# A change to a kernel

A Trainium2 kernel in raw Bass. Each change is traced through the code before it is run; then its result is given, and at the end why.

## The inputs

From the reference program:

~~~python
kernel_name = 'mk_sandwich_d1_jaxref_r4_c8e2fa'
_drawn_inputs = setup_inputs
def setup_inputs(seed: int=0):
    np.random.seed(seed)
    _w = jnp.asarray
    def _L0_attn_setup():
        import jax, jax.numpy as jnp
        import numpy as np
        B, N, D = (2, 512, 256)
        H = 16
        HD = D // H
        ROPE_BASE = 10000.0
        def _rotate_half(t):
            t = t.reshape(*t.shape[:-1], -1, 2)
            x1, x2 = (t[..., 0], t[..., 1])
            return jnp.stack((-x2, x1), axis=-1).reshape(*t.shape[:-2], -1)
        def _apply_rope(t, cos, sin):
            return t * cos + _rotate_half(t) * sin
        key = jax.random.key(seed)
        ks = jax.random.split(key, 5)
        s = 0.02
        return {'x': jax.random.normal(ks[0], (B, N, D), dtype=jnp.float32), 'qkv_w': jax.random.normal(ks[1], (3 * D, D), dtype=jnp.float32) * s, 'qkv_b': jax.random.normal(ks[2], (3 * D,), dtype=jnp.float32) * s, 'proj_w': jax.random.normal(ks[3], (D, D), dtype=jnp.float32) * s, 'proj_b': jax.random.normal(ks[4], (D,), dtype=jnp.float32) * s}
    _L0_attn_in = _L0_attn_setup()
    def _L0_ffn_setup():
        import jax, jax.numpy as jnp
        import numpy as np
        D_MODEL, D_FF, RANK = (256, 1024, 64)
        B, S = (4, 1024)
        key = jax.random.key(seed)
        ks = jax.random.split(key, 7)
        return {'x': jax.random.normal(ks[0], (B, S, D_MODEL), dtype=jnp.float32), 'U1': jax.random.normal(ks[1], (D_MODEL, RANK), dtype=jnp.float32) * 0.02, 'V1': jax.random.normal(ks[2], (RANK, D_FF), dtype=jnp.float32) * 0.02, 'b1': jnp.zeros((D_FF,), dtype=jnp.float32), 'U2': jax.random.normal(ks[3], (D_FF, RANK), dtype=jnp.float32) * 0.02, 'V2': jax.random.normal(ks[4], (RANK, D_MODEL), dtype=jnp.float32) * 0.02, 'b2': jnp.zeros((D_MODEL,), dtype=jnp.float32)}
    _L0_ffn_in = _L0_ffn_setup()
    _d = {'L0_attn_x': _L0_attn_in['x'], 'L0_attn_qkv_w': _L0_attn_in['qkv_w'], 'L0_attn_qkv_b': _L0_attn_in['qkv_b'], 'L0_attn_proj_w': _L0_attn_in['proj_w'], 'L0_attn_proj_b': _L0_attn_in['proj_b'], 'L0_ffn_U1': _L0_ffn_in['U1'], 'L0_ffn_V1': _L0_ffn_in['V1'], 'L0_ffn_b1': _L0_ffn_in['b1'], 'L0_ffn_U2': _L0_ffn_in['U2'], 'L0_ffn_V2': _L0_ffn_in['V2'], 'L0_ffn_b2': _L0_ffn_in['b2']}
    _x0 = _d['L0_attn_x']
    _d['L0_attn_x'] = jax.random.normal(jax.random.fold_in(jax.random.key(seed), 1), (8, 1024, 256), dtype=_x0.dtype)
    del _x0
    return _d
def setup_inputs(seed=0):
    import zlib
    import numpy as np
    out = dict(_drawn_inputs(seed))
    spreads = {'L0_ffn_b1': (0.0, 0.1), 'L0_ffn_b2': (0.0, 0.1)}
    factors = {'L0_ffn_U1': 3.368, 'L0_ffn_V1': 3.797}
    for name, (base, spread) in spreads.items():
        noise = np.random.default_rng([zlib.crc32(name.encode()), seed]).standard_normal(out[name].shape)
        drawn = base * np.exp(spread * noise) if base else spread * noise
        out[name] = jnp.asarray(drawn.astype(out[name].dtype))
    for name, factor in factors.items():
        out[name] = (out[name] * factor).astype(out[name].dtype)
    return out
~~~

## The kernel

This version passes the check below. Parts that the changes do not touch are left out, as marked.

~~~python
import numpy as np
import concourse.bass as bass
from concourse import mybir
from contextlib import ExitStack
class Sig:
    def __init__(self, handle):
        self.h, self.n = handle, 0
    def now(self):
        return self, self.n
class Line:
    def __init__(self):
        self.steps, self.seen = [], {}
    def wait(self, *events):
        for e in events:
            if e is None:
                continue
            sig, value = e
            if value > self.seen.get(id(sig), 0):
                self.seen[id(sig)] = value
                self.steps.append((None, sig, value))
    def do(self, fn, sig=None, inc=1):
        self.steps.append((fn, sig, inc))
        if sig is None:
            return None
        sig.n += inc
        return sig, sig.n
    def run(self, eng):
        for fn, sig, value in self.steps:
            if fn is None:
                eng.wait_ge(sig.h, value)
            else:
                ins = fn(eng)
                if sig is not None:
                    ins.then_inc(sig.h, value)
def block_kernel(nc, x, w_qkv, b_qk, b_v, w_proj, b_proj, u1, v1, b1, u2, v2, b2,
                 tab_cos, tab_sin, tri, eye, out):
    fp32, bf16, fp32r = mybir.dt.float32, mybir.dt.bfloat16, mybir.dt.float32r
    ALU, ACT, AX = mybir.AluOpType, mybir.ActivationFunctionType, mybir.AxisListType
    NB, NT, D, FF, RK = 8, 1024, 256, 1024, 64
    NG = 4 * NB
    TERMS_Q, TERMS_K = (0, 0, 0, 1, 1, 2), (0, 1, 2, 0, 1, 0)
    EPS = 1e-5
    SLOTS = 12
    LAG = 3
    LEAD = 15
    LOAD = 21
    WIDTHS = [(0, 0), (0, 1), (0, 2), (0, 3)] + [(1, j) for j in range(8)]
    MAXES = [(3, 0), (2, 0), (1, 0), (0, 0), (4, 0), (5, 0), (6, 0), (7, 0), (7, 1), (6, 1), (5, 1), (4, 1)]
    split = nc.dram_tensor("split_parts", (2, 3, 2, 16, 16, NT), bf16, kind="Internal").ap()
    mid = nc.dram_tensor("block_mid", (NB * NT, D), fp32, kind="Internal").ap()
# ... lines 51 to 53 left out
    with ExitStack() as ctx:
        def sem(name):
            return Sig(ctx.enter_context(nc.semaphore(name)))
        with ExitStack() as mem:
            def sb(name, shape, dt=fp32):
                return mem.enter_context(nc.sbuf_tensor(name, shape, dt))
            X = [sb(f"X{i}", [128, 8, D]) for i in range(3)]
            XH = sb("XH", [128, 4, D])
            XT = sb("XT", [128, 2, NT])
            EO = sb("EO", [128, 4, 512])
            TA = sb("TA", [128, 2, 512])
            TB = sb("TB", [128, 2, 512])
            PARTS = sb("PARTS", [128, 3, 4, 512], bf16)
            QK = [sb(f"QK{i}", [99, 2, 4, NT], bf16) for i in range(3)]
            V = [sb(f"V{i}", [128, 8, 16, 17]) for i in range(2)]
            PB = [sb(f"PB{i}", [128, 4, 512]) for i in range(4)]
            OT = [sb(f"OT{i}", [128, 512]) for i in range(2)]
            AT = sb("AT", [128, 8, D])
            ATT = sb("ATT", [128, 2, 512])
            Y = sb("Y", [128, 4, D])
            WQ = sb("WQ", [128, 2, 768])
            WP = sb("WP", [128, 2, D])
            BQ = sb("BQ", [128, 4])
            BQS = sb("BQS", [128, 4])
            BV = sb("BV", [128, D])
            BP = sb("BP", [128, D])
            COS = sb("COS", [128, NT])
            SIN = sb("SIN", [128, NT])
            TRI = sb("TRI", [128, 512])
            IDF = sb("IDF", [128, 128])
            IDB = sb("IDB", [128, 128], bf16)
            HALF = sb("HALF", [128, 4])
            ST = sb("ST", [128, 4, 6])
            MV = sb("MV", [128, 4, 2])
            VE = sb("VE", [128, 4])
            RS = sb("RS", [128, 4])
            NM = sb("NM", [128, 4])
            ST2 = sb("ST2", [128, 4, 6])
            MV2 = sb("MV2", [128, 4, 2])
            VE2 = sb("VE2", [128, 4])
            RS2 = sb("RS2", [128, 4])
            NM2 = sb("NM2", [128, 4])
            RC = sb("RC", [128, 4, 4])
            M = [sb(f"M{i}", [128, 4, 8]) for i in range(2)]
            MB = [sb(f"MB{i}", [128, 4, 4]) for i in range(2)]
            NR = sb("NR", [128, 32])
            NS = [sb(f"NS{i}", [128, 96], bf16) for i in range(2)]
            NSROW = [sb(f"NSROW{i}", [96, 128], bf16) for i in range(2)]
            MX = [mem.enter_context(nc.psum_tensor(f"MX{i}", [128, 512], fp32)) for i in range(3)]
            SS = [mem.enter_context(nc.psum_tensor(f"SS{i}", [128, 512], fp32)) for i in range(3)]
            PV = mem.enter_context(nc.psum_tensor("PV", [128, 512], fp32))
            MI = mem.enter_context(nc.psum_tensor("MI", [128, 512], fp32))
            pe, dve, act, pool, sp = (Line() for _ in range(5))
            s_wt = sem("s_weights")
            s_x = [sem(f"s_x{i}") for i in range(3)]
            s_cst = sem("s_consts")
            s_pv0 = sem("s_pv_zero")
            s_ln = sem("s_ln")
            s_pow = sem("s_pow")
            s_xh = sem("s_xhat")
            s_mi = sem("s_misc_pe")
            s_mia = sem("s_misc_act")
            s_miv = sem("s_misc_dve")
            s_rope = sem("s_rope")
            s_cast = sem("s_cast")
# ... lines 119 to 121 left out
            s_mx = sem("s_max_pe")
            s_mv = sem("s_max_dve")
            s_mc = sem("s_max_chain")
            s_st = sem("s_score_pe")
            s_ex = sem("s_exp")
            s_sel = sem("s_select")
            s_pv = sem("s_pv")
            s_ot = sem("s_out_copy")
            s_y = sem("s_y")
            s_pw2 = sem("s_pow2")
            s_res = sem("s_residual")
            s_mid = sem("s_mid")
            def dma(dst, src, sig):
                return sp.do(lambda e: e.dma_start(dst, src), sig, 16)
            dma(X[0][:, :, :], x_rows[0], s_x[0])
            for dst, src in ((IDF[:, :], eye), (WQ[:, :, :], w_qkv.rearrange("(k p) n -> p k n", p=128)),
                             (BQ[:, :], b_qk), (COS[:, :], tab_cos), (SIN[:, :], tab_sin),
                             (BV[:, :], b_v.partition_broadcast(128)), (TRI[:, :], tri),
                             (WP[:, :, :], w_proj.rearrange("(k p) n -> p k n", p=128)),
                             (BP[:, :], b_proj.partition_broadcast(128))):
                ev_w = dma(dst, src, s_wt)
            dma(X[1][:, :, :], x_rows[1], s_x[1])
            dve.do(lambda e: e.memset(HALF[:, :], -0.5), s_cst)
            for q in QK:
                dve.do(lambda e, q=q: e.memset(q[96:99, 1, :, :], 1.0), s_cst)
            for v in V:
                dve.do(lambda e, v=v: e.memset(v[:, :, :, 16:17], 1.0), s_cst)
            dve.do(lambda e: e.memset(PV[:, :], 0.0), s_pv0)
            dve.wait(ev_w)
            dve.do(lambda e: e.tensor_copy(IDB[:, :], IDF[:, :]), s_cst)
            dve.do(lambda e: e.tensor_scalar(BQS[:, 0:2], BQ[:, 0:2], 0.25, None, ALU.mult), s_cst)
            dve.do(lambda e: e.tensor_copy(BQS[:, 2:4], BQ[:, 2:4]), s_cst)
            ev_c = s_cst.now()
            for line in (pe, act, pool, sp):
                line.wait(ev_w, ev_c)
            ev = {"misc": None, "mx": [None] * 3, "pb": [None] * 4, "pair": 0}
            def normed(line_sig, stat, mv, ve, rs, nm, s_pw, src, sig):
                for j in range(4):
                    e1 = dve.do(lambda e, j=j: e.bn_stats(stat[:, j, :], src(j)), sig)
                dve.wait(e1)
                for j in range(4):
                    e1 = dve.do(lambda e, j=j: e.bn_aggr(mv[:, j, :], stat[:, j, :]), sig)
                dve.wait(e1)
                e2 = dve.do(lambda e: e.tensor_scalar(ve[:, :], mv[:, :, 1], EPS, None, ALU.add), sig)
                pool.wait(e2)
                return pool.do(lambda e: e.tensor_tensor(rs[:, :], ve[:, :], HALF[:, :], ALU.pow), s_pw)
            v_done = {}
            part_done = {}
            load_done = {}
            xt_free = {}
            def prep(b):
                xb = X[b % 3]
                cell = {}
                def ln(c):
                    def start():
                        dve.wait(cell["x"])
                        cell["pow"] = normed(None, ST, MV, VE, RS, NM, s_pow, lambda j: xb[:, 4 * c + j, :], s_ln)
                    def rest():
                        dve.wait(cell["pow"], cell.get("xh_free"))
                        e1 = dve.do(lambda e: e.scalar_tensor_tensor(
                            out=NM[:, :], in0=MV[:, :, 0], scalar=-1.0, in1=RS[:, :],
                            op0=ALU.mult, op1=ALU.mult), s_ln)
                        dve.wait(e1)
                        for j in range(4):
                            cell["xh"] = dve.do(lambda e, j=j: e.tensor_scalar(
                                XH[:, j, :], xb[:, 4 * c + j, :], RS[:, j:j + 1], NM[:, j:j + 1],
                                ALU.mult, ALU.add), s_xh)
                    return (start, None), (rest, None)
                def xt(c, k):
                    def start():
                        pe.wait(cell["xh"], ev["misc"])
                        for j in range(4):
                            fn = (lambda e, j=j: e.transpose(MI[:, 128 * j:128 * j + 128],
                                                             XH[:, j, 128 * k:128 * k + 128], IDF[:, :]))
                            cell["xh_free"] = pe.do(fn, s_mi if j == 3 else None)
                    def finish():
                        act.wait(cell["xh_free"], v_done.get(b - 1))
                        ev["misc"] = cell["xt", c] = act.do(lambda e: e.activation(
                            XT[:, k, 512 * c:512 * c + 512], MI[:, :], ACT.Copy), s_mia)
                    return start, finish
                def qk(c, m):
                    def start():
                        pe.wait(cell["xt", c], ev["misc"])
                        for k in range(2):
                            fn = (lambda e, k=k: e.matmul(
                                MI[:, :], WQ[:, k, 128 * m:128 * m + 128], XT[:, k, 512 * c:512 * c + 512],
                                start=(k == 0), stop=(k == 1)))
                            cell["qk"] = pe.do(fn, s_mi if k == 1 else None)
                    def finish():
                        act.wait(cell["qk"], ev.get(("eo", m // 2)))
                        ev["misc"] = cell["eo", m] = act.do(lambda e: e.activation(
                            EO[:, m, :], MI[:, :], ACT.Identity, bias=BQS[:, m:m + 1],
                            scale=0.25 if m < 2 else 1.0), s_mia)
                    return start, finish
                def bc(tab, c):
                    return tab[:, 512 * c:512 * c + 512].unsqueeze(1).to_broadcast([128, 2, 512])
                def rope(c, p, n):
                    pair = EO[:, 2 * p:2 * p + 2, :]
                    def start():
                        if n == 0:
                            pool.wait(cell["eo", 2 * p], cell["eo", 2 * p + 1], ev.get("rope"))
                            cell["r"] = pool.do(lambda e: e.tensor_tensor(TA[:, :, :], pair, bc(COS, c), ALU.mult), s_rope)
                        elif n == 1:
                            cell["r"] = pool.do(lambda e: e.tensor_tensor(TB[:, :, :], pair, bc(SIN, c), ALU.mult), s_rope)
                        elif n == 2:
                            pool.wait(cell["r"])
                            pool.do(lambda e: e.tensor_tensor(EO[:, 2 * p, :], TA[:, 0, :], TB[:, 1, :], ALU.subtract), s_rope)
                            ev["rope"] = cell["rr", p] = pool.do(lambda e: e.tensor_tensor(
                                EO[:, 2 * p + 1, :], TA[:, 1, :], TB[:, 0, :], ALU.add), s_rope)
                    return start, None
                def parts(c, p, n):
                    pair = EO[:, 2 * p:2 * p + 2, :]
                    def part(s):
                        return PARTS[:, s, 2 * p:2 * p + 2, :]
                    def start():
                        if n == 0:
                            dve.wait(cell["rr", p], ev.get(("parts", p)))
                            cell["c", p] = dve.do(lambda e: e.tensor_copy(part(0), pair), s_cast)
                        elif n == 1:
                            pool.wait(cell["c", p])
                            cell["c", p] = pool.do(lambda e: e.tensor_tensor(pair, pair, part(0), ALU.subtract), s_rope)
                        elif n == 2:
                            dve.wait(cell["c", p])
                            cell["c", p] = dve.do(lambda e: e.tensor_copy(part(1), pair), s_cast)
                        elif n == 3:
                            pool.wait(cell["c", p])
                            ev["eo", p] = cell["c", p] = pool.do(
                                lambda e: e.tensor_tensor(part(2), pair, part(1), ALU.subtract), s_rope)
                        else:
                            sp.wait(cell["c", p], load_done.get(4 * (b - 2) + 3), ev.get(("parts", p)))
                            for s in range(3):
                                for a in range(2):
                                    dst = split[b % 2, s, p, :, 8 * a:8 * a + 8, 512 * c:512 * c + 512]
                                    ev["parts", p] = part_done[b, p, c] = dma(
                                        dst.rearrange("h f t -> h f t"), PARTS[:, s, 2 * p + a, :], s_out[p])
                    return start, None
                def values(j0):
                    def start():
                        pe.wait(cell["xt", 0], cell["xt", 1], ev["misc"])
                        for j in (j0, j0 + 1):
                            for k in range(2):
                                fn = (lambda e, j=j, k=k: e.matmul(
                                    MI[:, 256 * (j - j0):256 * (j - j0) + 256], XT[:, k, 128 * j:128 * j + 128],
                                    WQ[:, k, 512:768], start=(k == 0), stop=(k == 1)))
                                cell["v"] = pe.do(fn, s_mi if (j, k) == (j0 + 1, 1) else None)
                        if j0 == 6:
                            v_done[b] = cell["v"]
                    def finish():
                        dve.wait(cell["v"], ev.get(("pv", b - 2)))
                        for j in (j0, j0 + 1):
                            ev["misc"] = ev["v", b] = dve.do(lambda e, j=j: e.tensor_tensor(
                                V[b % 2][:, j, :, 0:16],
                                MI[:, 256 * (j - j0):256 * (j - j0) + 256].rearrange("p (h d) -> p h d", h=16),
                                BV[:, :].rearrange("p (h d) -> p h d", h=16), ALU.add), s_miv)
                    return start, finish
                def load():
                    if b >= 2:
                        sp.wait(ev.get(("res", b - 3)))
                        dma(xb[:, :, :], x_rows[b], s_x[b % 3])
                    cell["x"] = s_x[b % 3].now()
                idle = (lambda: None, None)
                l0, l1 = ln(0), ln(1)
                units = [l0[0], idle, l0[1], idle, xt(0, 0), xt(0, 1), l1[0]]
                for c in range(2):
                    units += [qk(c, 0), qk(c, 1), rope(c, 0, 0), qk(c, 2), rope(c, 0, 1), qk(c, 3), rope(c, 0, 2)]
                    units += ([l1[1]] if c == 0 else []) + [rope(c, 1, n) for n in range(3)]
                    for n in range(5):
                        if n == 0 and c == 0:
                            units += [parts(c, 0, n), xt(1, 0), parts(c, 1, n), xt(1, 1)]
                        else:
                            units += [parts(c, 0, n), parts(c, 1, n)]
                return (load, None), units, [values(j) for j in (0, 2, 4, 6)]
            def load_group(g):
# ... lines 295 to 297 left out
                r = QK[slot]
                def rows(which, row, s0, n, same):
                    src = split[b % 2, s0, which, h0:h0 + 4, :, :].rearrange("h f t -> f h t")
                    for i in range(n):
                        if not same:
                            src = split[b % 2, s0 + i, which, h0:h0 + 4, :, :].rearrange("h f t -> f h t")
                        dma(r[row + 16 * i:row + 16 * i + 16, which, :, :], src, s_ld[slot])
                for t in range(6):
                    rows(0, 16 * t, TERMS_Q[t], 1, True)
                    rows(1, 16 * t, TERMS_K[t], 1, True)
                load_done[g] = s_ld[slot].now()
            max_ev = {}
            shift_done = {}
            def max_piece(g, s, h):
                t, part = MAXES[s]
                r = QK[g % 3]
                i = (48 * g + 4 * s + h) % 3
                k0 = 512 * part if t >= 4 else 0
                n = 512 if (t >= 4 and part == 0) else 128 * (t % 4 + 1)
                diag = t < 4 or part == 1
                pe.wait(load_done[g], ev["mx"][i])
                e1 = pe.do(lambda e: e.matmul(MX[i][:, 0:n], r[0:96, 0, h, 128 * t:128 * t + 128],
                                              r[0:96, 1, h, k0:k0 + n], start=True, stop=True), s_mx)
                dve.wait(e1, ev.get(("chain", g - 2)))
                acc = MB[g % 2][:, h, t - 4:t - 3] if part else M[g % 2][:, h, t:t + 1]
                if diag:
                    ev["mx"][i] = max_ev[g] = dve.do(lambda e: e.tensor_tensor_reduce(
                        MX[i][:, 0:n], MX[i][:, 0:n], TRI[:, 512 - n:512], 1.0, -3.0e38, ALU.add, ALU.max, acc), s_mv)
                else:
                    ev["mx"][i] = max_ev[g] = dve.do(lambda e: e.tensor_reduce(acc, MX[i][:, 0:n], AX.X, ALU.max), s_mv)
            def chain(g):
                m, mb, ns, row = M[g % 2], MB[g % 2], NS[g % 2], NSROW[g % 2]
                cell = {}
                flat = m[:, :, :].rearrange("p h t -> p (h t)")
                def start():
                    dve.wait(max_ev[g], ev.get(("ns", g - 2)))
                    e1 = dve.do(lambda e: e.tensor_tensor(m[:, :, 4:8], m[:, :, 4:8], mb[:, :, :], ALU.max), s_mc)
                    dve.wait(e1)
                    e1 = dve.do(lambda e: e.tensor_scalar(ns[:, 0:32], flat, -1.0, None, ALU.mult), s_mc)
                    dve.wait(e1)
                    e1 = ev["chain", g] = dve.do(lambda e: e.scalar_tensor_tensor(
                        out=NR[:, :], in0=flat, scalar=-1.0, in1=ns[:, 0:32], op0=ALU.mult, op1=ALU.subtract), s_mc)
                    dve.wait(e1)
                    e1 = dve.do(lambda e: e.tensor_copy(ns[:, 32:64], NR[:, :]), s_mc)
                    dve.wait(e1)
                    cell["ns"] = dve.do(lambda e: e.tensor_tensor(ns[:, 64:96], NR[:, :], ns[:, 32:64], ALU.subtract), s_mc)
                def turn():
                    pe.wait(cell["ns"], ev["misc"])
                    cell["t"] = ev["ns", g] = pe.do(lambda e: e.transpose(
                        MI[0:96, 0:64].bitcast(bf16), ns[:, :], IDB[:, :]), s_mi)
                def finish():
                    dve.wait(cell["t"], shift_done.get(g - 2))
                    ev["misc"] = e1 = dve.do(lambda e: e.tensor_copy(row[:, :], MI[0:96, 0:64].bitcast(bf16)), s_miv)
                    sp.wait(e1, ev.get(("qk", g - 3)))
                    for s in range(3):
                        shift_done[g] = dma(QK[g % 3][96 + s:97 + s, 0, :, :].rearrange("a h (t p) -> a (h t) p", p=128),
                                            row[32 * s:32 * s + 32, :], s_sh[g % 3])
                return (start, None), (turn, finish)
            st_count = [0]
            def score(g, s, h):
                c, j = WIDTHS[s]
                r, off = QK[g % 3], max(0, 128 * (j - 4 * c))
                w = 512 - off
                i = st_count[0] % 3
                st_count[0] += 1
                buf = PB[(SLOTS * g + s) % 4]
                pe.wait(shift_done[g], load_done[g], ev.get(("ss", i)))
                e1 = pe.do(lambda e: e.matmul(
                    SS[i][:, 0:w], r[0:99, 1, h, 128 * j:128 * j + 128],
                    r[0:99, 0, h, 512 * c + off:512 * c + 512], start=True, stop=True), s_st)
                if s == SLOTS - 1:
                    ev["qk", g] = e1
                act.wait(e1, ev["pb"][(SLOTS * g + s) % 4])
                ev["ss", i] = e2 = act.do(lambda e: e.activation(
                    buf[:, h, 0:w], SS[i][:, 0:w], ACT.Exp), s_ex)
                ev["p", g, s] = e2
                if h == 3 and j >= 4 * c:
                    pool.wait(e2)
                    ev["p", g, s] = pool.do(lambda e: e.affine_select(
                        buf[:, :, 0:128], buf[:, :, 0:128], pattern=[[0, 4], [1, 128]], base=0,
                        channel_multiplier=-1, compare_op=ALU.is_ge, fill=0.0), s_sel)
            ot_count = [0]
            def product(g, s):
# ... lines 381 to 386 left out
                for h in range(4):
                    e1 = pe.do(lambda e, h=h: e.matmul(
                        PV[32 * h:32 * h + 17, off:512], V[b % 2][:, j, 4 * (g % 4) + h, :], buf[:, h, 0:w],
                        start=(j == 0), stop=(j == 4 * c + 3)), s_pv if h == 3 else None)
                ev["pb"][k] = e1
                if s == SLOTS - 1 and g % 4 == 3:
                    ev["pv", b] = e1
                if j == 4 * c + 3:
                    o = OT[ot_count[0] % 2]
                    n = ot_count[0]
                    ot_count[0] += 1
                    act.wait(e1, ev.get(("ot", n - 2)))
                    e2 = ev["pvbank"] = act.do(lambda e: e.activation(o[:, :], PV[:, :], ACT.Copy), s_ot)
                    def start():
                        pe.wait(e2, ev["misc"])
                        for q in range(4):
                            ev["ot", n] = pe.do(lambda e, q=q: e.transpose(
                                MI[:, 128 * q:128 * q + 128], o[:, 128 * q:128 * q + 128], IDF[:, :]),
                                s_mi if q == 3 else None)
                    def finish():
                        v4 = MI[:, :].rearrange("p (q h d) -> p q h d", q=4, h=4)
                        dve.wait(ev["ot", n], ev.get(("att", c)))
                        e3 = dve.do(lambda e: e.reciprocal(RC[:, :, :].unsqueeze(3), v4[:, :, :, 16:17]), s_y)
                        dve.wait(e3)
                        h0 = 64 * (g % 4)
                        ev["misc"] = ev["at", b, c] = dve.do(lambda e: e.tensor_tensor(
                            AT[:, 4 * c:4 * c + 4, h0:h0 + 64].rearrange("p q (h d) -> p q h d", h=4),
                            v4[:, :, :, 0:16], RC[:, :, :].unsqueeze(3).to_broadcast([128, 4, 4, 16]), ALU.mult), s_y)
                    return start, finish
                return None
            def post(b, c):
                cell = {}
                def turn(k):
                    def start():
                        pe.wait(ev["at", b, c], ev["misc"])
                        for q in range(4):
                            cell["t"] = pe.do(lambda e, q=q: e.transpose(
                                MI[:, 128 * q:128 * q + 128], AT[:, 4 * c + q, 128 * k:128 * k + 128], IDF[:, :]),
                                s_mi if q == 3 else None)
                        ev["att", c] = cell["t"]
                    def finish():
                        act.wait(cell["t"], ev.get("attfree"))
                        ev["misc"] = cell["att"] = act.do(lambda e: e.activation(ATT[:, k, :], MI[:, :], ACT.Copy), s_mia)
                    return start, finish
                def proj(q0):
                    def start():
                        pe.wait(cell["att"], ev["misc"])
                        for q in (q0, q0 + 1):
                            for k in range(2):
                                cell["p"] = pe.do(lambda e, q=q, k=k: e.matmul(
                                    MI[:, 256 * (q - q0):256 * (q - q0) + 256], ATT[:, k, 128 * q:128 * q + 128],
                                    WP[:, k, :], start=(k == 0), stop=(k == 1)),
                                    s_mi if (q, k) == (q0 + 1, 1) else None)
                        ev["attfree"] = cell["p"]
                    def finish():
                        dve.wait(cell["p"], ev.get("yfree"))
                        for q in (q0, q0 + 1):
                            ev["misc"] = cell["y"] = dve.do(lambda e, q=q: e.tensor_tensor(
                                Y[:, q, :], MI[:, 256 * (q - q0):256 * (q - q0) + 256], BP[:, :], ALU.add), s_y)
                    return start, finish
                def norm():
                    def start():
                        dve.wait(cell["y"])
                        cell["pow"] = normed(None, ST2, MV2, VE2, RS2, NM2, s_pw2, lambda j: Y[:, j, :], s_y)
                    def rest():
                        dve.wait(cell["pow"])
                        e1 = dve.do(lambda e: e.scalar_tensor_tensor(
                            out=NM2[:, :], in0=MV2[:, :, 0], scalar=-1.0, in1=RS2[:, :],
                            op0=ALU.mult, op1=ALU.mult), s_y)
                        dve.wait(e1)
                        for j in range(4):
                            cell["y"] = dve.do(lambda e, j=j: e.tensor_scalar(
                                Y[:, j, :], Y[:, j, :], RS2[:, j:j + 1], NM2[:, j:j + 1], ALU.mult, ALU.add), s_y)
                    return (start, None), (rest, None)
                def residual(j0):
                    def start():
                        pool.wait(cell["y"])
                        ev["res", b] = pool.do(lambda e: e.tensor_tensor(
                            Y[:, j0:j0 + 2, :], Y[:, j0:j0 + 2, :], X[b % 3][:, 4 * c + j0:4 * c + j0 + 2, :], ALU.add), s_res)
                        if j0 == 2:
                            sp.wait(ev["res", b], ev.get("yfree"))
                            ev["yfree"] = dma(mid_rows[2 * b + c], Y[:, :, :], s_mid)
                    return start, None
# ... lines 470 to 473 left out
            def plan(t, unit):
                jobs.setdefault(t, []).append(unit)
            def spread(units, t0, t1):
                for n, u in enumerate(units):
                    plan(t0 + (t1 - t0) * n // len(units), u)
            per = 4 * SLOTS
            first = []
            for b in range(NB):
                load, qk_units, v_units = prep(b)
                if b < 2:
                    first.append(load)
                else:
                    plan(per * (b - 1) - 25, load)
                if b == 0:
# ... lines 488 to 494 left out
            def finish():
                while pending:
                    f = pending.pop()
                    if f:
                        f()
            def run(unit):
                finish()
                unit[0]()
                pending.append(unit[1])
# ... lines 504 to 521 left out
                def filler():
                    if queue:
                        run(queue.pop(0))
# ... lines 525 to 552 left out
        with ExitStack() as mem:
            def sb(name, shape, dt=fp32):
                return mem.enter_context(nc.sbuf_tensor(name, shape, dt))
            NP = NB
            X1 = [sb(f"F_X{i}", [128, 2, 4, D]) for i in range(5)]
            FXH = [sb(f"F_XH{i}", [128, 4, D]) for i in range(4)]
            FXT = sb("F_XT", [128, 2, 512])
            FP = [sb(f"F_P{i}", [128, 512], fp32r) for i in range(4)]
            H = [sb(f"F_H{i}", [128, 2, 8, 512]) for i in range(2)]
            FQ = [sb(f"F_Q{i}", [128, 512]) for i in range(2)]
            FY = [sb(f"F_Y{i}", [128, 2, 4, D]) for i in range(2)]
# ... lines 564 to 571 left out
            IDF = sb("F_IDF", [128, 128])
            HALF = sb("F_HALF", [128, 4])
            ST = sb("F_ST", [128, 4, 6])
            MV = sb("F_MV", [128, 4, 2])
            VE = sb("F_VE", [128, 4])
            RS = sb("F_RS", [128, 4])
            NM = sb("F_NM", [128, 4])
# ... lines 579 to 584 left out
            def ps(name):
                return mem.enter_context(nc.psum_tensor(name, [128, 512], fp32))
            TP, PP, QP = ps("F_TP"), ps("F_PP"), ps("F_QP")
            GP = [ps(f"F_GP{i}") for i in range(3)]
            YP = [ps(f"F_YP{i}") for i in range(2)]
# ... lines 590 to 596 left out
            f_o = [sem(f"f_out{i}") for i in range(2)]
            def dma(dst, src, sig):
                return sp.do(lambda e: e.dma_start(dst, src), sig, 16)
            def load_x(i):
                for a in range(2):
                    e = dma(X1[i % 5][:, a, :, :], mid_rows[2 * i + a], f_x[i % 5])
                return e
# ... lines 604 to 626 left out
            def front(i, a):
# ... lines 628 to 630 left out
                def s0():
                    dve.wait(x_ev[i])
                    for j in range(4):
                        e1 = dve.do(lambda e, j=j: e.bn_stats(ST[:, j, :], xs[:, a, j, :]), f_ln)
                    dve.wait(e1)
                    for j in range(4):
                        e1 = dve.do(lambda e, j=j: e.bn_aggr(MV[:, j, :], ST[:, j, :]), f_ln)
                    dve.wait(e1)
                    e1 = dve.do(lambda e: e.tensor_scalar(VE[:, :], MV[:, :, 1], EPS, None, ALU.add), f_ln)
                    pool.wait(e1)
                    cell["pow"] = pool.do(lambda e: e.tensor_tensor(RS[:, :], VE[:, :], HALF[:, :], ALU.pow), f_pow)
                def s1():
                    dve.wait(cell["pow"])
                    e1 = dve.do(lambda e: e.scalar_tensor_tensor(
                        out=NM[:, :], in0=MV[:, :, 0], scalar=-1.0, in1=RS[:, :],
                        op0=ALU.mult, op1=ALU.mult), f_ln)
                    dve.wait(e1, ev.get(("t", n - 4)))
                    for j in range(4):
                        cell["xh"] = dve.do(lambda e, j=j: e.tensor_scalar(
                            FXH[n % 4][:, j, :], xs[:, a, j, :], RS[:, j:j + 1], NM[:, j:j + 1], ALU.mult, ALU.add), f_xh)
                def turn(k):
                    def f():
                        pe.wait(cell["xh"], ev.get("xt"))
                        for j in range(4):
                            ev["t"] = ev["t", n] = pe.do(lambda e, j=j: e.transpose(
                                TP[:, 128 * j:128 * j + 128], FXH[n % 4][:, j, 128 * k:128 * k + 128], IDF[:, :]),
                                f_t if j == 3 else None)
                        act.wait(ev["t"], ev.get("u1"))
                        ev["xt"] = act.do(lambda e: e.activation(FXT[:, k, :], TP[:, :], ACT.Copy), f_xt)
                    return f
                def s4():
                    pe.wait(ev["xt"], ev.get("pp"))
                    for k in range(2):
                        ev["u1"] = pe.do(lambda e, k=k: e.matmul(
                            PP[:, :], U1[:, k, :], FXT[:, k, :], start=(k == 0), stop=(k == 1)), f_u1 if k else None)
                    p = FP[n % 4]
                    dve.wait(ev["u1"], ev.get(("v1", n - 4)))
                    e1 = dve.do(lambda e: e.tensor_copy(p[:, :], PP[:, :]), f_r)
                    dve.wait(e1)
                    ev["pp"] = ev["p", n] = dve.do(lambda e: e.tensor_tensor(
                        p[64:128, :], PP[64:128, :], p[64:128, :].bitcast(fp32), ALU.subtract), f_s)
                return [s0, s1], [turn(0), turn(1), s4]
            gelus = [0]
            def up(i, a, f):
                n = 2 * i + a
                m = gelus[0] % 3
                gelus[0] += 1
                p = FP[n % 4]
                pe.wait(ev["p", n], ev.get(("g", m)))
                pe.do(lambda e: e.matmul(GP[m][:, :], V1A[:, 128 * f:128 * f + 128], p[:, :], start=True, stop=False))
                e1 = ev["v1", n] = pe.do(lambda e: e.matmul(
                    GP[m][:, :], V1B[:, 128 * f:128 * f + 128], p[:, :], start=False, stop=True), f_v1)
                act.wait(e1, ev.get(("u2", i - 2)))
                ev["g", m] = ev["h", i, f] = act.do(lambda e: e.activation(
                    H[i % 2][:, a, f, :], GP[m][:, :], ACT.Gelu_apprx_tanh, bias=B1[:, f:f + 1]), f_g)
            def down(i, f):
                pe.wait(ev["h", i, f], ev.get("q"))
                for a in range(2):
                    e1 = pe.do(lambda e, a=a: e.matmul(
                        QP[64 * a:64 * a + 64, :], U2[:, f, :], H[i % 2][:, a, f, :], start=(f == 0), stop=(f == 7)),
                        f_u2 if (f, a) == (7, 1) else None)
                if f == 7:
                    ev["u2", i] = e1
                    dve.wait(e1, ev.get(("v2", i - 2)))
                    ev["q"] = ev["q", i] = dve.do(lambda e: e.tensor_copy(FQ[i % 2][:, :], QP[:, :]), f_q)
            def back(i):
                cell = {}
                y = FY[i % 2]
                def rows(j):
                    def f():
                        pe.wait(ev["q", i], ev.get(("yp", j % 2)))
                        e1 = ev["v2", i] = pe.do(lambda e: e.matmul(
                            YP[j % 2][:, :], FQ[i % 2][:, 128 * j:128 * j + 128], V2[:, :], start=True, stop=True), f_v2)
                        dve.wait(e1, ev.get(("o", i - 2)))
                        ev["yp", j % 2] = cell["y"] = dve.do(lambda e: e.tensor_tensor(
                            y[:, :, j, :], YP[j % 2][:, :].rearrange("p (a d) -> p a d", a=2),
                            B2[:, :].unsqueeze(1).to_broadcast([128, 2, D]), ALU.add), f_y)
                    return f
                def n0():
                    dve.wait(cell["y"])
                    for r in range(8):
                        e1 = dve.do(lambda e, r=r: e.bn_stats(ST2[:, r, :], y[:, r // 4, r % 4, :]), f_yn)
                    dve.wait(e1)
                    for r in range(8):
                        e1 = dve.do(lambda e, r=r: e.bn_aggr(MV2[:, r, :], ST2[:, r, :]), f_yn)
                    dve.wait(e1)
                    e1 = dve.do(lambda e: e.tensor_scalar(VE2[:, :], MV2[:, :, 1], EPS, None, ALU.add), f_yn)
                    pool.wait(e1)
                    cell["pow"] = pool.do(lambda e: e.tensor_tensor(RS2[:, :], VE2[:, :], HALF2[:, :], ALU.pow), f_p2)
                def n1():
                    dve.wait(cell["pow"])
                    e1 = dve.do(lambda e: e.scalar_tensor_tensor(
                        out=NM2[:, :], in0=MV2[:, :, 0], scalar=-1.0, in1=RS2[:, :],
# ... lines 724 to 731 left out
                    for a, e2 in ((0, cell["n"]), (1, e1)):
                        pool.wait(e2)
                        e3 = pool.do(lambda e, a=a: e.tensor_tensor(
                            y[:, a, :, :], y[:, a, :, :], X1[i % 5][:, a, :, :], ALU.add), f_res)
# ... lines 736 to 761 left out
            with nc.Block() as block:
                block.sync(sp.run)
                block.tensor(pe.run)
                block.vector(dve.run)
                block.scalar(act.run)
                block.gpsimd(pool.run)
def kernel(**inputs):
    import concourse.bacc as _bacc
# ... lines 770 to 772 left out
    H, HD, N = 16, 16, 1024
    def pairs(w):
        return [w.reshape(H, HD // 2, 2, -1)[:, :, p].reshape(128, -1) for p in range(2)]
    w, bias = a["L0_attn_qkv_w"], a["L0_attn_qkv_b"]
    rows = pairs(w[0:256]) + pairs(w[256:512]) + [w[512:768]]
    cols = pairs(bias[0:256]) + pairs(bias[256:512])
    freq = (np.float32(1.0) / np.power(np.float32(10000.0), np.arange(0, HD, 2, dtype=np.float32) / np.float32(HD))).astype(np.float32)
    angle = (np.arange(N, dtype=np.float32)[:, None] * freq[None, :]).astype(np.float32)
    tri = np.zeros((128, 512), np.float32)
    tri[:, 384:] = np.where(np.arange(128)[None, :] > np.arange(128)[:, None], np.float32(-3.0e38), np.float32(0))
    given = {
        "x": a["L0_attn_x"],
        "w_qkv": np.concatenate(rows, 0).T,
        "b_qk": np.concatenate(cols, 1),
        "b_v": bias[512:768],
        "w_proj": a["L0_attn_proj_w"].T,
        "b_proj": a["L0_attn_proj_b"],
        "u1": a["L0_ffn_U1"],
        "v1": a["L0_ffn_V1"],
        "b1": a["L0_ffn_b1"].reshape(8, 128).T,
        "u2": a["L0_ffn_U2"],
        "v2": a["L0_ffn_V2"],
        "b2": a["L0_ffn_b2"],
        "tab_cos": np.tile(np.cos(angle).T.astype(np.float32), (H, 1)),
        "tab_sin": np.tile(np.sin(angle).T.astype(np.float32), (H, 1)),
        "tri": tri,
        "eye": np.eye(128, dtype=np.float32),
    }
    arrays, args = {}, []
    for name, v in given.items():
        v = np.ascontiguousarray(v)
        arrays[name] = v
        args.append(nc.dram_tensor(name, v.shape, mybir.dt.from_np(v.dtype), kind="ExternalInput").ap())
    out = nc.dram_tensor("out", (8, 1024, 256), mybir.dt.float32, kind="ExternalOutput").ap()
# ... lines 807 to 810 left out
~~~

## The check

Each version is built for the chip and then run in the instruction-level simulator with its race detector on. The run must end, and the outputs must be finite and agree with the reference within bounds. A version can fail by a data race, a semaphore race, a deadlock, NaN or inf, wrong values, a read of memory that it has not written, or a refusal by the build. The simulator fills memory that was never written with NaN and refuses most reads of bytes that still belong to an earlier tile.

## Change 1, to the kernel above

~~~diff
--- before.py
+++ after.py
@@ -75,7 +75,8 @@
             WP = sb("WP", [128, 2, D])
             BQ = sb("BQ", [128, 4])
             BQS = sb("BQS", [128, 4])
-            BV = sb("BV", [128, D])
+            BV = sb("BV", [128, 2])
+            BVW = sb("BVW", [128, 2, 128])
             BP = sb("BP", [128, D])
             COS = sb("COS", [128, NT])
             SIN = sb("SIN", [128, NT])
@@ -99,8 +100,8 @@
             NR = sb("NR", [128, 32])
             NS = [sb(f"NS{i}", [128, 96], bf16) for i in range(2)]
             NSROW = [sb(f"NSROW{i}", [96, 128], bf16) for i in range(2)]
-            MX = [mem.enter_context(nc.psum_tensor(f"MX{i}", [128, 512], fp32)) for i in range(3)]
-            SS = [mem.enter_context(nc.psum_tensor(f"SS{i}", [128, 512], fp32)) for i in range(3)]
+            MX = [mem.enter_context(nc.psum_tensor(f"MX{i}", [128, 512], fp32)) for i in range(4)]
+            SS = [mem.enter_context(nc.psum_tensor(f"SS{i}", [128, 512], fp32)) for i in range(2)]
             PV = mem.enter_context(nc.psum_tensor("PV", [128, 512], fp32))
             MI = mem.enter_context(nc.psum_tensor("MI", [128, 512], fp32))
             pe, dve, act, pool, sp = (Line() for _ in range(5))
@@ -128,6 +129,7 @@
             s_pv = sem("s_pv")
             s_ot = sem("s_out_copy")
             s_y = sem("s_y")
+            s_yn = sem("s_ynorm")
             s_pw2 = sem("s_pow2")
             s_res = sem("s_residual")
             s_mid = sem("s_mid")
@@ -136,7 +138,7 @@
             dma(X[0][:, :, :], x_rows[0], s_x[0])
             for dst, src in ((IDF[:, :], eye), (WQ[:, :, :], w_qkv.rearrange("(k p) n -> p k n", p=128)),
                              (BQ[:, :], b_qk), (COS[:, :], tab_cos), (SIN[:, :], tab_sin),
-                             (BV[:, :], b_v.partition_broadcast(128)), (TRI[:, :], tri),
+                             (BV[:, :], b_v), (TRI[:, :], tri),
                              (WP[:, :, :], w_proj.rearrange("(k p) n -> p k n", p=128)),
                              (BP[:, :], b_proj.partition_broadcast(128))):
                 ev_w = dma(dst, src, s_wt)
@@ -151,10 +153,17 @@
             dve.do(lambda e: e.tensor_copy(IDB[:, :], IDF[:, :]), s_cst)
             dve.do(lambda e: e.tensor_scalar(BQS[:, 0:2], BQ[:, 0:2], 0.25, None, ALU.mult), s_cst)
             dve.do(lambda e: e.tensor_copy(BQS[:, 2:4], BQ[:, 2:4]), s_cst)
+            e1 = dve.do(lambda e: e.tensor_copy(BVW[:, :, :], BV[:, :].unsqueeze(2).to_broadcast([128, 2, 128])), s_cst)
+            pe.wait(e1, ev_w)
+            for k in range(2):
+                e1 = pe.do(lambda e, k=k: e.matmul(MI[:, 0:D], BVW[:, k, :], WP[:, k, :],
+                                                   start=(k == 0), stop=(k == 1)), s_mi if k else None)
+            dve.wait(e1)
+            dve.do(lambda e: e.tensor_tensor(BP[:, :], MI[:, 0:D], BP[:, :], ALU.add), s_cst)
             ev_c = s_cst.now()
             for line in (pe, act, pool, sp):
                 line.wait(ev_w, ev_c)
-            ev = {"misc": None, "mx": [None] * 3, "pb": [None] * 4, "pair": 0}
+            ev = {"misc": None, "mx": [None] * 4, "pb": [None] * 4, "pair": 0}
             def normed(line_sig, stat, mv, ve, rs, nm, s_pw, src, sig):
                 for j in range(4):
                     e1 = dve.do(lambda e, j=j: e.bn_stats(stat[:, j, :], src(j)), sig)
@@ -177,15 +186,15 @@
                         dve.wait(cell["x"])
                         cell["pow"] = normed(None, ST, MV, VE, RS, NM, s_pow, lambda j: xb[:, 4 * c + j, :], s_ln)
                     def rest():
-                        dve.wait(cell["pow"], cell.get("xh_free"))
+                        dve.wait(cell["pow"])
                         e1 = dve.do(lambda e: e.scalar_tensor_tensor(
                             out=NM[:, :], in0=MV[:, :, 0], scalar=-1.0, in1=RS[:, :],
                             op0=ALU.mult, op1=ALU.mult), s_ln)
-                        dve.wait(e1)
+                        act.wait(e1, cell.get("xh_free"))
                         for j in range(4):
-                            cell["xh"] = dve.do(lambda e, j=j: e.tensor_scalar(
-                                XH[:, j, :], xb[:, 4 * c + j, :], RS[:, j:j + 1], NM[:, j:j + 1],
-                                ALU.mult, ALU.add), s_xh)
+                            cell["xh"] = act.do(lambda e, j=j: e.activation(
+                                XH[:, j, :], xb[:, 4 * c + j, :], ACT.Identity,
+                                scale=RS[:, j:j + 1], bias=NM[:, j:j + 1]), s_xh)
                     return (start, None), (rest, None)
                 def xt(c, k):
                     def start():
@@ -267,12 +276,10 @@
                         if j0 == 6:
                             v_done[b] = cell["v"]
                     def finish():
-                        dve.wait(cell["v"], ev.get(("pv", b - 2)))
-                        for j in (j0, j0 + 1):
-                            ev["misc"] = ev["v", b] = dve.do(lambda e, j=j: e.tensor_tensor(
-                                V[b % 2][:, j, :, 0:16],
-                                MI[:, 256 * (j - j0):256 * (j - j0) + 256].rearrange("p (h d) -> p h d", h=16),
-                                BV[:, :].rearrange("p (h d) -> p h d", h=16), ALU.add), s_miv)
+                        act.wait(cell["v"], ev.get(("pv", b - 2)))
+                        ev["misc"] = ev["v", b] = act.do(lambda e: e.activation(
+                            V[b % 2][:, j0:j0 + 2, :, 0:16],
+                            MI[:, :].rearrange("p (j h d) -> p j h d", j=2, h=16), ACT.Copy), s_mia)
                     return start, finish
                 def load():
                     if b >= 2:
@@ -311,7 +318,7 @@
             def max_piece(g, s, h):
                 t, part = MAXES[s]
                 r = QK[g % 3]
-                i = (48 * g + 4 * s + h) % 3
+                i = (48 * g + 4 * s + h) % 4
                 k0 = 512 * part if t >= 4 else 0
                 n = 512 if (t >= 4 and part == 0) else 128 * (t % 4 + 1)
                 diag = t < 4 or part == 1
@@ -346,8 +353,8 @@
                     cell["t"] = ev["ns", g] = pe.do(lambda e: e.transpose(
                         MI[0:96, 0:64].bitcast(bf16), ns[:, :], IDB[:, :]), s_mi)
                 def finish():
-                    dve.wait(cell["t"], shift_done.get(g - 2))
-                    ev["misc"] = e1 = dve.do(lambda e: e.tensor_copy(row[:, :], MI[0:96, 0:64].bitcast(bf16)), s_miv)
+                    act.wait(cell["t"], shift_done.get(g - 2))
+                    ev["misc"] = e1 = act.do(lambda e: e.activation(row[:, :], MI[0:96, 0:64].bitcast(bf16), ACT.Copy), s_mia)
                     sp.wait(e1, ev.get(("qk", g - 3)))
                     for s in range(3):
                         shift_done[g] = dma(QK[g % 3][96 + s:97 + s, 0, :, :].rearrange("a h (t p) -> a (h t) p", p=128),
@@ -358,7 +365,7 @@
                 c, j = WIDTHS[s]
                 r, off = QK[g % 3], max(0, 128 * (j - 4 * c))
                 w = 512 - off
-                i = st_count[0] % 3
+                i = st_count[0] % 2
                 st_count[0] += 1
                 buf = PB[(SLOTS * g + s) % 4]
                 pe.wait(shift_done[g], load_done[g], ev.get(("ss", i)))
@@ -453,10 +460,11 @@
                         e1 = dve.do(lambda e: e.scalar_tensor_tensor(
                             out=NM2[:, :], in0=MV2[:, :, 0], scalar=-1.0, in1=RS2[:, :],
                             op0=ALU.mult, op1=ALU.mult), s_y)
-                        dve.wait(e1)
+                        act.wait(e1)
                         for j in range(4):
-                            cell["y"] = dve.do(lambda e, j=j: e.tensor_scalar(
-                                Y[:, j, :], Y[:, j, :], RS2[:, j:j + 1], NM2[:, j:j + 1], ALU.mult, ALU.add), s_y)
+                            cell["y"] = act.do(lambda e, j=j: e.activation(
+                                Y[:, j, :], Y[:, j, :], ACT.Identity,
+                                scale=RS2[:, j:j + 1], bias=NM2[:, j:j + 1]), s_yn)
                     return (start, None), (rest, None)
                 def residual(j0):
                     def start():
@@ -784,7 +792,7 @@
         "x": a["L0_attn_x"],
         "w_qkv": np.concatenate(rows, 0).T,
         "b_qk": np.concatenate(cols, 1),
-        "b_v": bias[512:768],
+        "b_v": bias[512:768].reshape(2, 128).T,
         "w_proj": a["L0_attn_proj_w"].T,
         "b_proj": a["L0_attn_proj_b"],
         "u1": a["L0_ffn_U1"],
~~~

### Trace

1. The diff, in its order:
- `BV` shrinks to [128, 2] and `BVW` [128, 2, 128] is new.
- `MX` goes from 3 to 4 banks and `SS` from 3 to 2.
- New semaphore `s_yn`.
- The `b_v` DMA loses its partition broadcast.
- The preamble gains a DVE copy into `BVW`, two matmuls into `MI`, and a DVE add into `BP`. `ev["mx"]` gets 4 entries.
- `ln.rest`: the four `XH` writes move from DVE to ACT (`s_xh`), and the `xh_free` wait moves with them.
- `values.finish` becomes one ACT copy on `s_mia`.
- `max_piece` uses index % 4.
- `chain.finish` moves to ACT.
- `score` uses index % 2.
- `norm.rest` writes `Y` on ACT (`s_yn`).
- The host reshapes `b_v` to (2, 128).T.

2. Space. PSUM holds 4 + 2 + `PV` + `MI` = 8 banks, all of them. SBUF per partition in bytes: X 24576, XH 4096, XT 8192, EO 8192, TA and TB 8192, PARTS 12288, QK 49152, V 17408, PB 32768, OT 4096, AT 8192, ATT 4096, Y 4096, WQ 6144, WP 2048. That is 193536. BVW and BP add 2048, COS and SIN 8192, TRI 2048, IDF and IDB 768, giving 206592. BV adds 8 and the small tensors 1872, giving 208472. The Trainium skill's SBUF page puts the usable size near 208 KiB, 212992 bytes. Growth over the passing code is 8 bytes before any rounding. It fits.

3. Is the folded bias right? `BV[p, k]` = bias[512 + 128k + p]. `BVW[:, k, :]` repeats it over 128 columns, so `MI[m, n]` = sum over k, p of bv[128k + p] * `WP[p, k, n]`, the same in each row m. Softmax weights are normalised by the ones column (`RC`), so adding bv to V adds bv to each attention row, and the projection turns that into this row. `AT` places head h of group g at 64*(g % 4) + 16h, the original order. The algebra holds.

4. Is the preamble ordered? `dve.wait(ev_w)` asks for all nine loads (144) before `BV` is read. `pe.wait(e1, ev_w)` covers `BVW` and `WP`. `dve.wait(e1)` on `s_mi` = 1 covers the `MI` read. `ev_c = s_cst.now()` comes after the `BP` add, and PE waits for it before its next use of `MI`. DVE itself has no `ev_c` wait, but a later `proj.finish` on DVE waits for a PE event, and PE passed `ev_c`. That closes the `BP` read.

5. Bank rotation. In `max_piece`, i runs 0, 1, 2, 3 with h, since 48g + 4s is a multiple of 4. Each use waits on `ev["mx"][i]`, the DVE read four pieces earlier. `score` alternates 0, 1 and waits on `ev["ss", i]`, the `Exp` two scores back. Both are closed by those waits.

6. `values.finish`: the input is 512 columns of `MI` viewed as j=2, h=16, d=16; the output is `V[b % 2][:, j0:j0 + 2, :, 0:16]` of the same shape. All fp32, ACT may read PSUM, and the free dimensions are three. `act.wait(cell["v"], ev.get(("pv", b - 2)))` carries both old waits. `ev["v", b]` is kept under the same name; its reader in `product` lies in left-out lines.

7. `chain.finish`: ACT reads bf16 in PSUM, which is legal for reads, and writes bf16 to SBUF. It waits on the transpose and `shift_done.get(g - 2)`. The SP DMA waits on its event. `s_mia` is raised by ACT only, `s_xh` now by ACT only, `s_y` stays DVE only and `s_yn` is ACT only. No semaphore has two incrementing engines.

8. `norm.rest`: ACT reads `RS2` and `NM2`. Who rewrites them next? The next `norm.start` follows `proj.finish`, which waits `ev.get("yfree")`, the DMA issued after the residual, which waited on `cell["y"]` (`s_yn`). So the ACT reads finish before the next DVE and Pool writes. Closed.

9. `ln.rest`: are its inputs ready? ACT waits `e1`, the `NM` write, which DVE issued after waiting `cell["pow"]` and, earlier, `cell["x"]`. `RS`, `NM` and `xb` are therefore ready. The write of `XH` waits `xh_free` on ACT; across blocks the new cell is empty, but ACT's own `xt.finish` had waited for the transposes. Closed.

10. Who overwrites `RS` and `NM` after the ACT reads? Each is one buffer, shared by chunk 0 and chunk 1. Formerly DVE read them, and DVE's later event `e2` in `normed` came after those reads on its queue. Now ACT reads them. Block 0, from `units`: `l0[0]`, idle, `l0[1]`, idle, `xt(0,0)`, `xt(0,1)`, `l1[0]`.
- `l0[1]`: DVE writes `NM`; ACT then runs four `activation`s with `scale=RS[:, j:j+1]`, `bias=NM[:, j:j+1]`.
- `xt(0,0)`, `xt(0,1)`: PE waits `cell["xh"]`, ACT waits PE. Neither DVE nor Pool waits on anything here.
- `l1[0]`: `dve.wait(cell["x"])`, the X DMA already seen; bn_stats, bn_aggr, the add into `VE`; then `pool.wait(e2)` and `pool.do(... rs ... ALU.pow)` writes `RS`.

Pool's waits up to here are `ev_w`, `ev_c`, and two `s_ln` values. DVE's are `ev_w`, the load, its own events, the preamble's `s_mi` and the first `s_pow`. None follows the ACT reads. `RS` can be rewritten while ACT still reads it for j = 1..3.

11. Could other work in block 0 supply the edge? A `max_piece` would make DVE wait on PE, which had waited on `s_xh`. But the first `max_piece` needs `load_done[0]`, whose data come from `parts`, which follow `rope` and `qk`, all later than `l1[0]`. Rope's Pool waits on ACT's `eo` also come later. So the left-out scheduling lines cannot put a legitimate such wait before `l1[0]` in block 0.

12. `NM` has the same hole. `l1[1]` in block 0 comes after `rope(0,0,2)` but before `parts(0,0,0)`. DVE now waits only `cell["pow"]`; the removed `cell.get("xh_free")` was the DVE wait that stood behind `s_xh`. It now sits on ACT, after the `NM` write has been issued. The pow was queued on Pool before the rope waits, so it gives no edge. Later blocks, with max pieces between, may be ordered by luck.

13. Weighing. The bias fold, bank counts, operand rules and single-engine semaphores hold. The certain fault is the missing order from ACT's chunk 0 reads of `RS` to Pool's chunk 1 write, first met in block 0, followed by the like hazard on `NM`. Values might survive by timing, but the race detector should report the unordered accesses first. The forecast is a data race.

Verdict before the run: it fails with a data race (chance of passing: 7 in 100).

### Result

The version failed with a data race.

~~~text
RaceCondition: Single-core race (core 0)
WRITE(RS) without proper synchronization with prior op READ(RS) which is Activation instruction #1, but this WRITE is only synchronized with Activation instructions through #0.
Prior Instruction I-14629 : ACT Activation wait:S[s_ln]>=10 out=[dt.float32@XH_set:[[1024, 128], [1, 256]]] in=[dt.float32@X0_set:[[2048, 128], [1, 256]], dt.float32@NM_set:[[4, 128], [1, 1]], dt.float32@RS_set:[[4, 128], [1, 1]], 0] func=ActivationFunctionType.Identity  update:S[s_xhat]++1
Current Instruction I-18756 :  PL TensorTensor wait:S[s_ln]>=19 out=[dt.float32@RS_set:[[4, 128], [1, 4]]] in=[dt.float32@VE_set:[[4, 128], [1, 4]], dt.float32@HALF_set:[[4, 128], [1, 4]]] op=AluOpType.pow  update:S[s_pow]++1
~~~

## Trying a fix

Step 10 found this fault: Pool's second-chunk `RS` write, `s_ln` >= 19, is ordered through ACT #0, while ACT #1, released at `s_ln` >= 10, reads `RS`. Step 12's `NM` shares it. One DVE wait in `ln.start` on the last `XH` event orders both.

~~~diff
--- before.py
+++ after.py
@@ -184,5 +184,5 @@
                 def ln(c):
                     def start():
-                        dve.wait(cell["x"])
+                        dve.wait(cell["x"], ev.get("xh"))
                         cell["pow"] = normed(None, ST, MV, VE, RS, NM, s_pow, lambda j: xb[:, 4 * c + j, :], s_ln)
                     def rest():
@@ -193,5 +193,5 @@
                         act.wait(e1, cell.get("xh_free"))
                         for j in range(4):
-                            cell["xh"] = act.do(lambda e, j=j: e.activation(
+                            ev["xh"] = cell["xh"] = act.do(lambda e, j=j: e.activation(
                                 XH[:, j, :], xb[:, 4 * c + j, :], ACT.Identity,
                                 scale=RS[:, j:j + 1], bias=NM[:, j:j + 1]), s_xh)
~~~

DVE waits for all earlier `XH` activations before the statistics, so its later `NM` write follows their reads, and Pool's `RS` write follows through `e2`. The event crosses blocks because `ev` is shared. The wait names work already emitted, so no cycle arises, and `s_xh` is raised by ACT alone. No buffer grows. `RS2` and `NM2` are ordered through `yfree`. The remaining risk is a fault in left-out lines or values; a pass is likely. Chance of passing: 88 in 100.

The patched version passed the check.

The run confirms that the one added DVE wait removes the reported race and leaves no other that the check finds; the patched version was not run on a chip. The patch cures the fault and keeps the change. It also holds the next chunk's `bn_stats`, `bn_aggr` and `VE` write until ACT's `XH` work is done, although only the `RS` and `NM` writes need that order. The `NM` hazard was not tested alone.

## Why change 1 failed

The message reports a missing order. The rule is in the Trainium skill's page "Trainium Architecture — The Big Picture": engines run independently, and only semaphores order them. In the passing kernel DVE itself read `RS` and `NM`, so `pool.wait(e2)` on a later DVE event covered those reads; `NM` was also written by DVE. After the change ACT reads them, and no wait of Pool or DVE before chunk 1's `RS` write reaches those reads. A chip could therefore scale chunk 0 rows with chunk 1's `RS`. How often it would do so was not measured.

The trace in hindsight. The forecast was right, and step 10 decided it. One detail there is too narrow: "while ACT still reads it for j = 1..3". Nothing protects j = 0 either; the message names Activation #1, likely j = 0, and says that the write is synchronised only through #0.

Steps 6 and 11 touched left-out lines. The message agrees with the order that step 10 assumed and says nothing of step 6's reader in `product`. Step 12's `NM` hazard is real by the code and was not reported; the patched version closes it with the same DVE wait. Its pass also agrees with the fit, the bias fold and the bank rotation.

To carry over. When reads of a buffer that is later rewritten move to another engine, find every later writer of it and check that its waits, direct or through other engines, reach the new reader's completion. An event of the old reader's queue covers those reads only if that queue has waited for them, directly or through other engines.
